# A change to a kernel

A Trainium2 kernel in Tile for eight cores. Each change is traced through the code before it is run; then its result is given, and at the end why.

## The inputs

From the reference program:

~~~python
kernel_name = 'mk_xattn_ffn_d1_seqx_r4_190d19'
~~~

The reference program's inputs, by name, type and shape, before any split over the cores:

~~~text
x: bfloat16 [16, 256, 256]
ctx_1024: bfloat16 [16, 256, 256]
L0_xattn_Wq: bfloat16 [256, 16, 64]
L0_xattn_bq: bfloat16 [16, 64]
L0_xattn_Wk: bfloat16 [256, 16, 64]
L0_xattn_bk: bfloat16 [16, 64]
L0_xattn_Wv: bfloat16 [256, 16, 64]
L0_xattn_bv: bfloat16 [16, 64]
L0_xattn_Wo: bfloat16 [16, 64, 256]
L0_xattn_bo: bfloat16 [256]
L0_ffn_wq: bfloat16 [256, 256]
L0_ffn_bq: bfloat16 [256]
L0_ffn_wk: bfloat16 [256, 256]
L0_ffn_bk: bfloat16 [256]
L0_ffn_wv: bfloat16 [256, 256]
L0_ffn_bv: bfloat16 [256]
L0_ffn_wo: bfloat16 [256, 256]
L0_ffn_bo: bfloat16 [256]
L0_ffn_ln1_g: bfloat16 [256]
L0_ffn_ln1_b: bfloat16 [256]
L0_ffn_ln2_g: bfloat16 [256]
L0_ffn_ln2_b: bfloat16 [256]
L0_ffn_wr: bfloat16 [256, 8]
L0_ffn_w1: bfloat16 [8, 256, 1024]
L0_ffn_b1: bfloat16 [8, 1024]
L0_ffn_w2: bfloat16 [8, 1024, 256]
L0_ffn_b2: bfloat16 [8, 256]
~~~

## The kernel

This version passes the check below.

~~~python
import numpy as np
import concourse.bass as bass
from concourse import mybir
from concourse.libnrt import PhysicalAddress, get_dma_mask_from_physical, logical_to_physical_core_id
from concourse.masks import make_identity
F32 = mybir.dt.float32
F32R = mybir.dt.float32r
F16 = mybir.dt.float16
BF = mybir.dt.bfloat16
I32 = mybir.dt.int32
I16 = mybir.dt.int16
U32 = mybir.dt.uint32
ACT = mybir.ActivationFunctionType
ALU = mybir.AluOpType
AX = mybir.AxisListType
E = mybir.EngineType
EPS = 1e-5
FEPS = float(np.finfo(np.float32).eps)
CAPACITY = 1024.0
KEEP = 1.0 - 0.2
R_HI = 1e25
R_LO = 1e-33
def input_shard_spec():
    eight = ("core_a", "core_b", "hbm")
    return {"x": (eight, None, None), "ctx_1024": (eight, None, None)}
def kernel(tc, ins, outs):
    nc = tc.nc
    pe, dve, act, pool = nc.tensor, nc.vector, nc.scalar, nc.gpsimd
    full = lambda h: h[tuple(slice(None) for _ in h.shape)]
    ins = {k: full(v) for k, v in ins.items()}
    out = full(outs[0])
    pid = nc.sync.partition_id()
    tab = np.zeros((8, 8), np.float32)
    for r in range(8):
        tab[r, :r] = 1.0
    below_d = nc.inline_tensor(tab, name="below_tab")
    def run(safe):
        with (
            tc.sbuf_pool(name="c", bufs=1) as cp,
            tc.sbuf_pool(name="w", bufs=1) as wp,
            tc.sbuf_pool(name="t", bufs=2) as tp,
        ):
            x_sb = wp.tile([128, 4, 256], BF, name="x_sb")
            c_sb = wp.tile([128, 4, 256], BF, name="c_sb")
            nc.sync.dma_start(out=c_sb[:], in_=ins["ctx_1024"].flatten_outer_dims().rearrange("(t p) d -> p t d", p=128))
            nc.scalar.dma_start(out=x_sb[:], in_=ins["x"].flatten_outer_dims().rearrange("(t p) d -> p t d", p=128))
            def ldw(name, src, k, n, eng):
                t = wp.tile([128, k, n], BF, name=name, tag=name)
                eng.dma_start(out=t[:], in_=src.rearrange("(k p) n -> p k n", p=128))
                return t
            bpa = wp.tile([16, 128], BF, name="bpa")
            Wk = ldw("Wk", ins["L0_xattn_Wk"].rearrange("a h d -> a (h d)"), 2, 1024, nc.sync)
            Wq = ldw("Wq", ins["L0_xattn_Wq"].rearrange("a h d -> a (h d)"), 2, 1024, nc.sync)
            nc.sync.dma_start(out=bpa[0:8, :], in_=ins["L0_xattn_bq"].flatten().rearrange("(c p) -> c p", p=128))
            Wv = ldw("Wv", ins["L0_xattn_Wv"].rearrange("a h d -> a (h d)"), 2, 1024, nc.sync)
            nc.sync.dma_start(out=bpa[8:16, :], in_=ins["L0_xattn_bv"].flatten().rearrange("(c p) -> c p", p=128))
            Wo = ldw("Wo", ins["L0_xattn_Wo"].rearrange("h d m -> (h d) m"), 8, 256, nc.sync)
            bpb = wp.tile([80, 128], BF, name="bpb")
            pool.memset(bpb[64:72, :], 0.0)
            for i, nm in enumerate(("ln1_g", "ln1_b", "ln2_g", "ln2_b")):
                nc.sync.dma_start(out=bpb[72 + 2 * i:74 + 2 * i, :], in_=ins["L0_ffn_" + nm].rearrange("(c p) -> c p", p=128))
            nc.sync.dma_start(
                out=bpb[64:68, :].rearrange("p (j s) -> p j s", s=32)[:, :, 0:16],
                in_=ins["L0_ffn_bq"].rearrange("(c j d) -> c j d", c=4, j=4),
            )
            nc.sync.dma_start(out=bpb[68:70, :], in_=ins["L0_ffn_bv"].rearrange("(c p) -> c p", p=128))
            nc.sync.dma_start(out=bpb[0:64, :], in_=ins["L0_ffn_b1"].flatten().rearrange("(c p) -> c p", p=128))
            w2d = {}
            for nm in ("wq", "wk", "wv"):
                w2d[nm] = ldw("f" + nm, ins["L0_ffn_" + nm], 2, 256, nc.sync)
            wr_b = ldw("wr_b", ins["L0_ffn_wr"], 2, 8, nc.sync)
            wo2 = ldw("wo2", ins["L0_ffn_wo"], 2, 256, nc.sync)
            bo_r = wp.tile([1, 256], BF, name="bo_r")
            nc.sync.dma_start(out=bo_r[:], in_=ins["L0_xattn_bo"][None, :])
            bo2_r = wp.tile([1, 256], BF, name="bo2_r")
            nc.sync.dma_start(out=bo2_r[:], in_=ins["L0_ffn_bo"][None, :])
            b2_r = wp.tile([8, 256], BF, name="b2_r")
            nc.sync.dma_start(out=b2_r[:], in_=ins["L0_ffn_b2"][:, :])
            below = wp.tile([1, 8], F32, name="below")
            nc.sync.dma_start(out=below[:], in_=below_d[bass.ds(pid, 1), :])
            W1 = wp.tile([128, 8, 2, 1024], BF, name="W1")
            W2 = wp.tile([128, 8, 8, 256], BF, name="W2")
            for e in range(8):
                nc.sync.dma_start(out=W1[:, e], in_=ins["L0_ffn_w1"][e].rearrange("(k p) n -> p k n", p=128))
                nc.sync.dma_start(out=W2[:, e], in_=ins["L0_ffn_w2"][e].rearrange("(k p) n -> p k n", p=128))
            idb = cp.tile([128, 128], BF, name="idb")
            make_identity(nc, idb[:])
            id16 = cp.tile([128, 128], F16, name="id16")
            make_identity(nc, id16[:])
            cnt = cp.tile([1, 17], F16, name="cnt")
            mhalf = cp.tile([128, 4], F32, name="mhalf")
            pool.memset(mhalf[:], -0.5)
            id32 = cp.tile([128, 128], F32, name="id32")
            idr = cp.tile([128, 128], F32R, name="idr")
            ones16 = cp.tile([128, 128], F16, name="ones16")
            onesr = cp.tile([128, 128], F32R, name="onesr")
            onesb = cp.tile([1, 1], BF, name="onesb")
            ones32 = cp.tile([1, 128], F32, name="ones32")
            k2c = cp.tile([128, 1], F32, name="k2c")
            wqkp_t = wp.tile([128, 2, 2, 4, 4, 32], F32R, name="wqkp", tag="hT1")
            wqkp = [wqkp_t[:, w] for w in range(2)]
            V2 = wp.tile([128, 4, 16, 17], F16, name="V2")
            NM2 = 4
            M2_t = wp.tile([128, NM2, 2, 128], F32R, name="M2", tag="M2")
            M2s = [M2_t[:, i] for i in range(NM2)]
            rzs = wp.tile([128, 2, 8, 2, 2, 1], F32, name="rzs")
            tri = cp.tile([128, 128], F16, name="tri")
            io8 = cp.tile([128, 8], F32, name="io8")
            iota = cp.tile([128, 1024], F16, name="iota")
            wrg = wp.tile([128, 2, 2, 8], F16, name="wrg")
            def constants():
                pool.memset(onesb[:], 1.0)
                pool.memset(ones16[:], 1.0)
                pool.memset(wqkp_t[:].bitcast(F32), 0.0)
                pool.memset(V2[:, :, :, 16:17], 1.0)
                dve.tensor_copy(id32[:], id16[:])
                dve.tensor_copy(idr[:], id16[:])
                dve.tensor_reduce(k2c[:], id16[:].rearrange("p (j s) -> p j s", s=32)[:, :, 16], AX.X, ALU.add)
                pool.tensor_copy(onesr[:], ones16[:])
                pool.memset(ones32[:], 1.0)
                pool.memset(M2_t[:].bitcast(F32), 0.0)
                pool.affine_select(out=tri[:], in_=ones16[:], compare_op=ALU.is_gt, fill=0.0, base=0, pattern=[[1, 128]], channel_multiplier=-1)
                pool.iota(io8[:], pattern=[[1, 8]], base=0, channel_multiplier=0, allow_small_or_imprecise_dtypes=True)
                pool.iota(iota[:], pattern=[[1, 1024]], base=1, channel_multiplier=0, allow_small_or_imprecise_dtypes=True)
            x1 = wp.tile([128, 4, 256], F32, name="x1")
            h0 = wp.tile([128, 4, 256], F32, name="h0", tag="h0")
            h1T = wp.tile([128, 2, 512], F32R, name="h1T", tag="h1T")
            z2 = wp.tile([128, 4, 256], F16, name="z2")
            h2T = wp.tile([128, 2, 512], F16, name="h2T", tag="h2T")
            Lg = wp.tile([128, 4, 8], F32, name="Lg")
            V = wp.tile([128, 4, 16, 65], F16, name="V", tag="bigC")
            dve.memset(V[:, :, :, 64:65], 1.0)
            OT = wp.tile([128, 8, 512], F16, name="OT", tag="bigE")
            O = wp.tile([128, 4, 16, 64], F16, name="O", tag="O")
            O2 = wp.tile([128, 4, 16, 16], F16, name="O2")
            O2T = wp.tile([128, 2, 512], F16, name="O2T")
            x2a = wp.tile([128, 4, 256], F16, name="x2a")
            cT = wp.tile([128, 2, 512], BF, name="cT", tag="cT")
            xT = wp.tile([128, 2, 512], F16, name="xT")
            with (
                tc.psum_pool(name="ps_st", bufs=5) as p_st,
                tc.psum_pool(name="ps_pj", bufs=3) as p_pj,
            ):
                def pj(shape, dt, name):
                    return p_pj.tile(shape, dt, name=name, tag="pj")
                warm = wp.tile([128, 512], BF, name="warm", tag="O")
                dve.memset(warm[:], 0.0)
                act.activation(warm[:, 0:2], warm[:, 2:4], ACT.Exp)
                pw = p_st.tile([128, 512], F32, name="pw", tag="st")
                def ramp(n, dst, w, src):
                    for _ in range(n):
                        pe.matmul(dst, lhsT=w, rhs=src, start=True, stop=True)
                ramp(6, pw[:, 0:480], warm[:, 32:160], warm[:, 32:512])
                for b in range(2):
                    pt = pj([128, 2, 2, 128], BF, "ptc")
                    for t in range(2):
                        for k in range(2):
                            pe.transpose(pt[:, k, t, :], c_sb[:, 2 * b + t, k * 128:(k + 1) * 128], idb[:])
                    act.activation(cT[:, :, b * 256:(b + 1) * 256], pt[:].rearrange("p k t f -> p k (t f)"), ACT.Copy)
                mvx = wp.tile([128, 4, 2], F32, name="mvx")
                rsx = wp.tile([128, 4], F32, name="rsx")
                def xnorm(b):
                    for t in (2 * b, 2 * b + 1):
                        st6 = tp.tile([128, 6], F32, name="st6")
                        dve.bn_stats(st6[:], x_sb[:, t, :])
                        dve.bn_aggr(mvx[:, t, :], st6[:])
                    r = rsx[:, 2 * b:2 * b + 2]
                    dve.tensor_scalar(r, mvx[:, 2 * b:2 * b + 2, 1], EPS, None, ALU.add)
                    pool.tensor_tensor(r, r, mhalf[:, 0:2], ALU.pow)
                    pt = pj([128, 2, 2, 128], F16, "ptx")
                    for t in range(2):
                        xn = tp.tile([128, 256], F16, name="xn")
                        dve.tensor_scalar(xn[:], x_sb[:, 2 * b + t, :], mvx[:, 2 * b + t, 0:1], rsx[:, 2 * b + t:2 * b + t + 1], ALU.subtract, ALU.mult)
                        for k in range(2):
                            pe.transpose(pt[:, k, t, :], xn[:, k * 128:(k + 1) * 128], id16[:])
                    dve.tensor_copy(xT[:, :, b * 256:(b + 1) * 256], pt[:].rearrange("p k t f -> p k (t f)"))
                xnorm(0)
                constants()
                bta_p = pj([128, 16], BF, "bta_p")
                pe.transpose(bta_p[:], bpa[:], idb[0:16, 0:16])
                bta = cp.tile([128, 16], F32, name="bta")
                dve.tensor_copy(bta[:], bta_p[:])
                bvb = cp.tile([128, 8], BF, name="bvb")
                dve.tensor_copy(bvb[:], bta[:, 8:16])
                bt = cp.tile([128, 80], F32, name="bt")
                bv2b = cp.tile([128, 2], BF, name="bv2b")
                wcs = cp.tile([128, 2, 8], F32, name="wcs")
                def late_biases():
                    btb_p = pj([128, 80], BF, "btb_p")
                    pe.transpose(btb_p[:], bpb[:], idb[0:80, 0:80])
                    dve.tensor_copy(bt[:], btb_p[:])
                    dve.tensor_copy(bv2b[:], bt[:, 68:70])
                    for k in range(2):
                        for a in range(2):
                            dve.tensor_scalar(wrg[:, a, k, :], wr_b[:, k, :], bt[:, 76 + 2 * a + k:77 + 2 * a + k], None, ALU.mult)
                    pcs = pj([128, 2, 8], F32, "pcs")
                    for a in range(2):
                        for k in range(2):
                            pe.matmul(pcs[:, a, :], lhsT=ones16[:], rhs=wrg[:, a, k, :], start=(k == 0), stop=(k == 1))
                    dve.tensor_copy(wcs[:], pcs[:])
                def fold_bias(row, bcol, Wt, nk, name):
                    pr = pj([1, 256], F32, "pr")
                    for k in range(nk):
                        pe.matmul(pr[:], lhsT=bcol[:, k:k + 1], rhs=Wt[:, k, :], start=(k == 0), stop=False)
                    pe.matmul(pr[:], lhsT=onesb[0:1, 0:1], rhs=row[:], start=False, stop=True)
                    r = cp.tile([1, 256], F16, name=name)
                    dve.tensor_copy(r[:], pr[:])
                    return r
                def weights2():
                    for w, nm in enumerate(("wk", "wq")):
                        for k in range(2):
                            pool.tensor_copy(wqkp[w][:, k, :, :, 0:16], w2d[nm][:, k, :].rearrange("p (c j d) -> p c j d", c=4, j=4))
                    pool.tensor_copy(wv2[:], w2d["wv"][:])
                wv2 = wp.tile([128, 2, 256], F32R, name="wv2")
                def vproj(t):
                    if True:
                        for n in range(2):
                            pv = pj([128, 512], F32, "pv")
                            for k in range(2):
                                pe.matmul(pv[:], lhsT=cT[:, k, t * 128:(t + 1) * 128], rhs=Wv[:, k, n * 512:(n + 1) * 512], start=(k == 0), stop=(k == 1))
                            dst = V[:, t, 8 * n:8 * n + 8, 0:64]
                            if n == 0:
                                act.activation(dst, pv[:].rearrange("p (h d) -> p h d", d=64), ACT.Copy)
                            else:
                                dve.tensor_copy(dst, pv[:].rearrange("p (h d) -> p h d", d=64))
                def xproj(b, cp_):
                    bs = slice(b * 256, (b + 1) * 256)
                    KT = tp.tile([128, 2, 256], F32R, name="KT", tag="KT", bufs=3)
                    QT = tp.tile([128, 2, 256], F32R, name="QT", tag="QT")
                    for W, src, dst in ((Wk, cT, KT), (Wq, xT, QT)):
                        p = pj([128, 2, 256], F32, "pkq")
                        for u in range(2):
                            c = 2 * cp_ + u
                            for k in range(2):
                                pe.matmul(p[:, u, :], lhsT=W[:, k, c * 128:(c + 1) * 128], rhs=src[:, k, bs], start=(k == 0), stop=(k == 1))
                        if dst is KT:
                            dve.tensor_copy(KT[:], p[:])
                        else:
                            for u in range(2):
                                act.activation(QT[:, u, :], p[:, u, :], ACT.Identity, bias=bta[:, 2 * cp_ + u:2 * cp_ + u + 1])
                    return KT, QT
                def xmax(KT, QT, u):
                    M = tp.tile([128, 2, 128], F32R, name="M", tag="K2", bufs=3)
                    pool.memset(M[:].bitcast(F32), 0.0)
                    for i in range(2):
                        sp = p_st.tile([128, 2, 256], F32, name="sp", tag="st")
                        for q in range(2):
                            pe.matmul(sp[:, q, :], lhsT=QT[64 * i:64 * i + 64, u, q * 128:(q + 1) * 128], rhs=KT[64 * i:64 * i + 64, u, :], start=True, stop=True)
                        dve.tensor_reduce(M[:, :, 64 * i], sp[:], AX.X, ALU.max, negate=True)
                    pm = pj([128, 2, 128], F32R, "pmx")
                    for q in range(2):
                        pe.transpose(pm[:, q, :], M[:, q, :], idr[:])
                    mT = tp.tile([128, 256], F32R, name="mT", tag="Q2", bufs=3)
                    dve.tensor_copy(mT[:], pm[:].rearrange("p a b -> p (a b)").bitcast(F32))
                    return mT
                def xscore(KT, QT, u, safe):
                    mT = xmax(KT, QT, u) if safe else None
                    sts = [p_st.tile([128, 2, 256], F32, name=f"stp{i}", tag="st") for i in range(2)]
                    for k in range(2):
                        for i in range(2):
                            pe.matmul(
                                sts[i][:, k, :],
                                lhsT=KT[64 * i:64 * i + 64, u, k * 128:(k + 1) * 128],
                                rhs=QT[64 * i:64 * i + 64, u, :],
                                start=True, stop=not safe,
                            )
                        if safe:
                            for i in range(2):
                                pe.matmul(sts[i][:, k, :], lhsT=onesr[64 * i:64 * i + 64, :], rhs=mT[64 * i:64 * i + 64, :], start=False, stop=True)
                    Ps = []
                    for i in range(2):
                        P = tp.tile([128, 2, 256], BF, name="P", tag="P", bufs=8)
                        act.activation(P[:], sts[i][:], ACT.Exp, scale=0.125)
                        Ps.append(P)
                    return Ps
                def xav(b, c, Ps):
                    op = pj([128, 2, 2, 65], F32, "op")
                    for i in range(2):
                        for q in range(2):
                            for k in range(2):
                                pe.matmul(op[:, q, i, :], lhsT=Ps[i][:, k, q * 128:(q + 1) * 128], rhs=V[:, 2 * b + k, 2 * c + i, :], start=(k == 0), stop=(k == 1))
                    rz = rzs[:, b, c]
                    dve.reciprocal(rz, op[:, :, :, 64:65])
                    dve.tensor_tensor(out=O[:, 2 * b:2 * b + 2, 2 * c:2 * c + 2, :], in0=op[:, :, :, 0:64], in1=rz.to_broadcast([128, 2, 2, 64]), op=ALU.mult)
                def xtrans(b, cp_):
                    pt = pj([128, 2, 2, 128], F16, "pto")
                    for u in range(2):
                        for t in range(2):
                            pe.transpose(pt[:, u, t, :], O[:, 2 * b + t, 4 * cp_ + 2 * u:4 * cp_ + 2 * u + 2, :].rearrange("p h d -> p (h d)"), id16[:])
                    dve.tensor_copy(OT[:, 2 * cp_:2 * cp_ + 2, b * 256:(b + 1) * 256], pt[:].rearrange("p u t f -> p u (t f)"))
                def g_outproj(b):
                    bs = slice(b * 256, (b + 1) * 256)
                    ts = slice(2 * b, 2 * b + 2)
                    pos_ = [pj([128, 256], F32, f"po{t}") for t in range(2)]
                    for t in range(2):
                        tt = 2 * b + t
                        for c in range(8):
                            pe.matmul(pos_[t][:], lhsT=OT[:, c, tt * 128:(tt + 1) * 128], rhs=Wo[:, c, :], start=(c == 0), stop=False)
                        pe.matmul(pos_[t][:], lhsT=ones16[0:1, :], rhs=boR[:], start=False, stop=True)
                        dve.tensor_tensor(out=x1[:, tt, :], in0=x_sb[:, tt, :], in1=pos_[t][:], op=ALU.add)
                    mv = tp.tile([128, 2, 2], F32, name="mv1")
                    for t in range(2):
                        st6 = tp.tile([128, 6], F32, name="st6")
                        dve.bn_stats(st6[:], x1[:, 2 * b + t, :])
                        dve.bn_aggr(mv[:, t, :], st6[:])
                    a = tp.tile([128, 2, 2], F32, name="a1")
                    dve.tensor_scalar(a[:, 1, :], mv[:, :, 1], 1.0 + EPS, EPS * EPS, ALU.mult, ALU.add)
                    dve.tensor_scalar(a[:, 0, :], mv[:, :, 1], EPS, None, ALU.add)
                    pool.tensor_tensor(a[:].rearrange("p a b -> p (a b)"), a[:].rearrange("p a b -> p (a b)"), mhalf[:], ALU.pow)
                    yield
                    z1 = tp.tile([128, 2, 256], F32, name="z1", tag="zz")
                    pz = pj([128, 2, 2, 128], F32, "pz")
                    for t in range(2):
                        dve.tensor_scalar(z1[:, t, :], x1[:, 2 * b + t, :], mv[:, t, 0:1], a[:, 1, t:t + 1], ALU.subtract, ALU.mult)
                        for k in range(2):
                            pe.transpose(pz[:, k, t, :], z1[:, t, k * 128:(k + 1) * 128], id32[:])
                    for k in range(2):
                        act.activation(h1T[:, k, bs], pz[:, k].rearrange("p t f -> p (t f)"), ACT.Identity, bias=bt[:, 74 + k:75 + k], scale=bt[:, 72 + k:73 + k])
                    for t in range(2):
                        pool.tensor_scalar(h0[:, 2 * b + t, :], x1[:, 2 * b + t, :], mv[:, t, 0:1], a[:, 0, t:t + 1], ALU.subtract, ALU.mult)
                def sv2(b):
                    for t in (2 * b, 2 * b + 1):
                        pv2 = pj([128, 256], F32, "pv2")
                        for k in range(2):
                            pe.matmul(pv2[:], lhsT=h1T[:, k, t * 128:(t + 1) * 128], rhs=wv2[:, k, :], start=(k == 0), stop=(k == 1))
                        act.activation(V2[:, t, :, 0:16], pv2[:].rearrange("p (h d) -> p h d", d=16), ACT.Copy)
                RAMP = (0, 0)
                def sproj(b, c):
                    bs = slice(b * 256, (b + 1) * 256)
                    K2 = tp.tile([128, 256], F32R, name="K2", tag="K2", bufs=3)
                    Q2 = tp.tile([128, 256], F32R, name="Q2", tag="Q2", bufs=3)
                    for w, dst in ((0, K2), (1, Q2)):
                        pp = pj([128, 256], F32, "pp")
                        for k in range(2):
                            pe.matmul(pp[:], lhsT=wqkp[w][:, k, c].rearrange("p j s -> p (j s)"), rhs=h1T[:, k, bs], start=(k == 0), stop=(k == 1))
                        if w:
                            act.activation(dst[:], pp[:], ACT.Identity, bias=bt[:, 64 + c:65 + c])
                        else:
                            dve.tensor_scalar(dst[:], pp[:], k2c[:], None, ALU.add)
                    return K2, Q2
                def smax(b, c, K2, Q2, half):
                    mview = M2s[(4 * b + c) % NM2].rearrange("p q (j s) -> p j q s", s=32)
                    js = (2 * half, 2 * half + 1)
                    sps = [p_st.tile([128, 2, 256], F32, name=f"s2p{j}", tag="st") for j in js]
                    for q in range(2):
                        for sp, j in zip(sps, js):
                            pe.matmul(
                                sp[:, q, :],
                                lhsT=Q2[32 * j:32 * j + 32, q * 128:(q + 1) * 128],
                                rhs=K2[32 * j:32 * j + 32, :],
                                start=True, stop=True, tile_position=(32 * j, 0),
                            )
                    for sp, j in zip(sps, js):
                        dve.tensor_reduce(mview[:, j, :, 16], sp[:], AX.X, ALU.max, negate=True)
                def smaxT(b, c, Q2):
                    M2 = M2s[(4 * b + c) % NM2]
                    pm = pj([128, 2, 128], F32R, "pm")
                    for q in range(2):
                        pe.transpose(pm[:, q, :], M2[:, q, :], idr[:])
                    dve.tensor_tensor(out=Q2[:], in0=Q2[:].bitcast(F32), in1=pm[:].rearrange("p a b -> p (a b)").bitcast(F32), op=ALU.add)
                def sexp(b, c, K2, Q2, half):
                    js = (2 * half, 2 * half + 1)
                    sts = [p_st.tile([128, 2, 256], F32, name=f"t2p{j}", tag="st") for j in js]
                    for k in range(2):
                        for st, j in zip(sts, js):
                            pe.matmul(
                                st[:, k, :],
                                lhsT=K2[32 * j:32 * j + 32, k * 128:(k + 1) * 128],
                                rhs=Q2[32 * j:32 * j + 32, :],
                                start=True, stop=True, tile_position=(32 * j, 0),
                            )
                    P2s = []
                    for st in sts:
                        P2 = tp.tile([128, 2, 256], BF, name="P2", tag="P", bufs=8)
                        act.activation(P2[:], st[:], ACT.Exp, scale=0.25)
                        P2s.append(P2)
                    return P2s
                def sav(b, c, P2s, half):
                    js = (2 * half, 2 * half + 1)
                    bank = pj([128, 512], F32, "o2p")
                    o2p = bank[:, 0:68].rearrange("p (q i d) -> p q i d", q=2, i=2)
                    flat = P2s[0][:].rearrange("p k q -> p (k q)")
                    ramp(RAMP[b], bank[:, 68:508], flat[:, 0:128], flat[:, 0:440])
                    for i, j in enumerate(js):
                        for q in range(2):
                            for k in range(2):
                                pe.matmul(o2p[:, q, i, :], lhsT=P2s[i][:, k, q * 128:(q + 1) * 128], rhs=V2[:, 2 * b + k, 4 * c + j, :], start=(k == 0), stop=(k == 1))
                    rz = tp.tile([128, 2, 2, 1], F32, name="rz2")
                    dve.reciprocal(rz[:], o2p[:, :, :, 16:17])
                    h = 4 * c + 2 * half
                    dve.tensor_tensor(out=O2[:, 2 * b:2 * b + 2, h:h + 2, :], in0=o2p[:, :, :, 0:16], in1=rz[:].to_broadcast([128, 2, 2, 16]), op=ALU.mult)
                def g_soutput(b):
                    bs = slice(b * 256, (b + 1) * 256)
                    ts = slice(2 * b, 2 * b + 2)
                    pt = pj([128, 2, 2, 128], F16, "pto2")
                    for t in range(2):
                        for k in range(2):
                            pe.transpose(pt[:, k, t, :], O2[:, 2 * b + t, 8 * k:8 * k + 8, :].rearrange("p h d -> p (h d)"), id16[:])
                    act.activation(O2T[:, :, bs], pt[:].rearrange("p k t f -> p k (t f)"), ACT.Copy)
                    x2 = x2a[:, ts, :]
                    banks = [pj([128, 512], F32, f"po2{t}") for t in range(2)]
                    pos_ = [bk[:, 0:256] for bk in banks]
                    for t in range(2):
                        tt = 2 * b + t
                        if b == 1:
                            ramp(3 - 2 * t, banks[t][:, 256:512], O2T[:, 0, 0:128], O2T[:, 0, bs])
                        for k in range(2):
                            pe.matmul(pos_[t], lhsT=O2T[:, k, tt * 128:(tt + 1) * 128], rhs=wo2[:, k, :], start=(k == 0), stop=False)
                        pe.matmul(pos_[t], lhsT=ones16[0:1, :], rhs=bo2R[:], start=False, stop=True)
                        dve.tensor_tensor(out=x2[:, t, :], in0=h0[:, tt, :], in1=pos_[t], op=ALU.add)
                    yield
                    mv = tp.tile([128, 2, 2], F32, name="mv3")
                    for t in range(2):
                        tt = 2 * b + t
                        pz = pj([128, 2, 128], F16, f"pz2{t}")
                        for k in range(2):
                            pe.transpose(pz[:, k, :], x2[:, t, k * 128:(k + 1) * 128], id16[:])
                        act.activation(h2T[:, :, tt * 128:(tt + 1) * 128], pz[:], ACT.Copy)
                        st6 = tp.tile([128, 6], F32, name="st6")
                        dve.bn_stats(st6[:], x2[:, t, :])
                        dve.bn_aggr(mv[:, t, :], st6[:])
                    r3 = tp.tile([128, 2], F32, name="r3")
                    dve.tensor_scalar(r3[:], mv[:, :, 1], EPS, None, ALU.add)
                    pool.tensor_tensor(r3[:], r3[:], mhalf[:, 0:2], ALU.pow)
                    mc = tp.tile([128, 2, 8], F32, name="mc")
                    for t in range(2):
                        dve.tensor_scalar(mc[:, t, :], wcs[:, 0, :], mv[:, t, 0:1], None, ALU.mult)
                    plb = pj([128, 512], F32, "pl")
                    pl = plb[:, 0:16].rearrange("p (t e) -> p t e", t=2)
                    if b == 1:
                        ramp(4, plb[:, 16:272], h2T[:, 0, 256:384], h2T[:, 0, 256:512])
                    for t in range(2):
                        tt = 2 * b + t
                        for k in range(2):
                            pe.matmul(pl[:, t, :], lhsT=h2T[:, k, tt * 128:(tt + 1) * 128], rhs=wrg[:, 0, k, :], start=(k == 0), stop=(k == 1))
                    lm = tp.tile([128, 2, 8], F32, name="lm")
                    dve.tensor_tensor(out=lm[:], in0=pl, in1=mc[:], op=ALU.subtract)
                    for t in range(2):
                        dve.scalar_tensor_tensor(Lg[:, 2 * b + t, :], lm[:, t, :], r3[:, t:t + 1], wcs[:, 1, :], ALU.mult, ALU.add)
                    for t in range(2):
                        dve.tensor_scalar(z2[:, 2 * b + t, :], x2[:, t, :], mv[:, t, 0:1], r3[:, t:t + 1], ALU.subtract, ALU.mult)
                def g_cross(b, safe):
                    KQ = {0: xproj(b, 0)}
                    if b == 0 and not safe:
                        ramp(10, pw[:, 0:480], warm[:, 32:160], warm[:, 32:512])
                    S = {0: xscore(*KQ[0], 0, safe)}
                    for t in (2 * b, 2 * b + 1):
                        vproj(t)
                    yield
                    for c in range(8):
                        if c % 2 == 0 and c < 6:
                            KQ[c // 2 + 1] = xproj(b, c // 2 + 1)
                        if c < 7:
                            S[c + 1] = xscore(*KQ[(c + 1) // 2], (c + 1) % 2, safe)
                        xav(b, c, S.pop(c))
                        if c % 2 == 1:
                            xtrans(b, c // 2)
                        yield
                def g_self(b):
                    sv2(b)
                    KQ = {0: sproj(b, 0)}
                    yield
                    P2s = {}
                    for c in range(5):
                        if c < 3:
                            KQ[c + 1] = sproj(b, c + 1)
                        for half in range(2):
                            if c < 4:
                                smax(b, c, *KQ[c], half)
                            if c > 0:
                                P2s[half] = sexp(b, c - 1, *KQ[c - 1], half)
                                if half:
                                    sav(b, c - 1, P2s[0], 0)
                            yield
                        if c < 4:
                            smaxT(b, c, KQ[c][1])
                        if c > 0:
                            sav(b, c - 1, P2s[1], 1)
                def chain(*gs):
                    for g in gs:
                        yield from g
                def together(*gs):
                    gs = list(gs)
                    while gs:
                        for g in list(gs):
                            try:
                                next(g)
                            except StopIteration:
                                gs.remove(g)
                def ok_check():
                    ext = cp.tile([128, 2], F32, name="ext")
                    dve.tensor_reduce(ext[:, 0:1], rzs[:].rearrange("p b c q i o -> p (b c q i o)"), AX.X, ALU.max)
                    dve.tensor_reduce(ext[:, 1:2], rzs[:].rearrange("p b c q i o -> p (b c q i o)"), AX.X, ALU.min)
                    bad = cp.tile([128, 2], F32, name="bad")
                    dve.tensor_scalar(bad[:, 0:1], ext[:, 0:1], R_HI, None, ALU.is_le)
                    dve.tensor_scalar(bad[:, 1:2], ext[:, 1:2], R_LO, None, ALU.is_ge)
                    bad16 = cp.tile([128, 1], F16, name="bad16")
                    dve.tensor_tensor(out=bad16[:], in0=bad[:, 0:1], in1=bad[:, 1:2], op=ALU.mult)
                    pbad = pj([1, 1], F32, "pbad")
                    pe.matmul(pbad[:], lhsT=bad16[:], rhs=ones16[:, 0:1], start=True, stop=True)
                    dve.tensor_copy(cnt[:, 16:17], pbad[:])
                g = g_cross(0, safe)
                next(g)
                late_biases()
                xnorm(1)
                boR = fold_bias(bo_r, bvb, Wo, 8, "boR")
                bo2R = fold_bias(bo2_r, bv2b, wo2, 2, "bo2R")
                weights2()
                together(g)
                if safe:
                    first = chain(g_cross(1, True), g_outproj(0), g_self(0), g_soutput(0), g_outproj(1))
                    together(first)
                else:
                    first = chain(g_outproj(0), g_self(0), g_soutput(0))
                    for i, _ in enumerate(g_cross(1, safe)):
                        if i % 4 != 3:
                            next(first, None)
                    op1 = g_outproj(1)
                    next(op1)
                    for _ in range(3):
                        next(first, None)
                    next(op1, None)
                ok_check()
                together(chain(g_self(1), g_soutput(1)), first)
            with (
                tc.psum_pool(name="ps_xy", bufs=1) as p_xy,
                tc.psum_pool(name="ps_h", bufs=4) as p_h,
            ):
                def ph4(shape, dt, name):
                    return p_h.tile(shape, dt, name=name, tag="ph")
                R = lambda name, shape, d=F32: wp.tile(shape, d, name=name)
                top = R("top", [128, 4, 8])
                idx = R("idx", [128, 4, 8], U32)
                mk = R("mk", [128, 4, 2, 8], F16)
                for t in range(4):
                    dve.max(top[:, t, :], Lg[:, t, :])
                    dve.max_index(idx[:, t, :], top[:, t, :], Lg[:, t, :])
                dve.tensor_tensor(
                    out=mk[:],
                    in0=io8[:, None, None, :].to_broadcast([128, 4, 2, 8]),
                    in1=idx[:, :, 0:2, None].to_broadcast([128, 4, 2, 8]),
                    op=ALU.is_equal,
                )
                ptotb = ph4([128, 512], F32, "ptot")
                ptot = ptotb[:, 0:24].rearrange("p (a e) -> p a e", a=3)
                ramp(12, ptotb[:, 24:280], z2[:, 0, 0:128], z2[:, 0, :])
                for t in range(4):
                    for a in range(2):
                        pe.matmul(ptot[:, 0, :], lhsT=ones16[:], rhs=mk[:, t, a, :], start=(t == 0 and a == 0), stop=(t == 3 and a == 1))
                for t in range(4):
                    pe.matmul(ptot[:, 1:3, :], lhsT=ones16[:], rhs=mk[:, t], start=(t == 0), stop=(t == 3))
                pcumb = ph4([128, 512], F32, "pcum")
                pcum = pcumb[:, 0:64].rearrange("p (t f) -> p t f", t=4)
                for t in range(4):
                    for u in range(t):
                        pe.matmul(pcum[:, t, :], lhsT=ones16[:], rhs=mk[:, u].rearrange("p a e -> p (a e)"), start=(u == 0), stop=False)
                    pe.matmul(pcum[:, t, :], lhsT=tri[:], rhs=mk[:, t].rearrange("p a e -> p (a e)"), start=(t == 0), stop=True)
                tot = R("tot", [128, 3, 8])
                dve.tensor_copy(tot[:], ptot)
                ni = R("ni", [1, 2, 8], I32)
                dve.tensor_scalar(ni[:, 0, :], tot[0:1, 0, :], 1.0, None, ALU.max)
                nst = R("nst", [128, 8])
                zer8 = R("zer8", [128, 8])
                pool.memset(zer8[:], 0.0)
                dve.tensor_tensor_scan(nst[:], tot[:, 0, :], zer8[:], 0.0, ALU.add, ALU.add)
                dve.tensor_tensor(out=nst[:], in0=nst[:], in1=tot[:, 0, :], op=ALU.subtract)
                WHY = "each count is a sum of one-hot entries over the 512 local tokens, at least 1 by the max above"
                def regs(eng_t, row, lo, hi):
                    _, v = nc.values_load_multi_w_load_instructions(ni[0:1, row, :], engines=(eng_t,), min_val=lo, max_val=hi, skip_runtime_bounds_check_because=WHY)
                    return v
                prb = ph4([128, 512], F32, "prb")
                ramp(6, prb[0:64, 0:256], mk[:].rearrange("p t a e -> p (t a e)"), z2[:, 1, :])
                shp = {}
                for et, eng in ((E.DVE, dve), (E.PE, pe), (E.Activation, act)):
                    v = regs(et, 0, 1, 512)
                    rr = [eng.shape_register(i) for i in range(8)]
                    for h in range(2):
                        eng.move_shape(rr[4 * h:4 * h + 4], [[(1, v[4 * h + i])] for i in range(4)])
                    shp[et] = rr
                cum = R("cum", [128, 4, 2, 8])
                mask = R("mask", [128, 4, 8])
                t0 = R("t0", [128, 4, 8])
                rk = R("rk", [128, 4, 8])
                dve.tensor_tensor(out=mask[:], in0=mk[:, :, 0, :], in1=mk[:, :, 1, :], op=ALU.add)
                dve.tensor_copy(cum[:], pcum.rearrange("p t (a e) -> p t a e", a=2))
                dve.tensor_tensor(out=t0[:], in0=cum[:, :, 0, :], in1=cum[:, :, 1, :], op=ALU.add)
                dve.scalar_tensor_tensor(rk[:], t0[:], 1.0, mask[:], ALU.add, ALU.mult)
                dve.tensor_copy(ni[:, 1, :], nst[0:1, :])
                sv = regs(E.DVE, 1, 0, 1024)
                dve.tensor_copy(cnt[:, 0:16], tot[0:1, 1:3].rearrange("p a e -> p (a e)"))
                cg = R("cg", [1, 8, 17], F16)
                with tc.collective(replica_groups=[list(range(8))], shared_outs=[cg[:]], sems=1) as cc:
                    (recv,) = cc.sems
                    cc.remote_dma_broadcast_einops(cg[:], cnt[:], remote_sem=recv, repeat="R p f -> S p R f")
                    cc.wait_inc(recv, 16, acquire=[cg[:]])
                yT = wp.tile([128, 2, 1540], F16, name="yT")
                sp_, sa_, sd_ = shp[E.PE], shp[E.Activation], shp[E.DVE]
                hTs = [wp.tile([128, 8, 512], BF, name=f"hT{i}", tag=("bigE", "hT1")[i]) for i in range(2)]
                yb_t = wp.tile([128, 2, 2, 512], F16, name="yb", tag="Wk")
                pool.memset(yb_t[:], 0.0)
                ybs = [yb_t[:, i] for i in range(2)]
                Ds = {}
                def onehot(e):
                    D = wp.tile([128, 4, 512], BF, name="D", tag=("M2", "Wq")[e % 2])
                    for t in range(4):
                        dve.tensor_scalar(D[:, t, :].shape_from_register(sd_[e]), iota[:, 0:512].shape_from_register(sd_[e]), rk[:, t, e:e + 1], None, ALU.is_equal)
                    Ds[e] = D
                def dispatch(e):
                    D = Ds.pop(e)
                    px = p_xy.tile([128, 2, 512], F32, name="px")
                    for k in range(2):
                        for t in range(4):
                            pe.matmul(px[:, k, :].shape_from_register(sp_[e]), lhsT=z2[:, t, k * 128:(k + 1) * 128], rhs=D[:, t, :].shape_from_register(sp_[e]), start=(t == 0), stop=(t == 3))
                    xg = tp.tile([128, 2, 512], BF, name="xg", tag="KT", bufs=3)
                    for k in range(2):
                        act.activation(xg[:, k, :].shape_from_register(sa_[e]), px[:, k, :].shape_from_register(sa_[e]), ACT.Identity, bias=bt[:, 78 + k:79 + k], scale=bt[:, 76 + k:77 + k])
                    return xg
                def up(e, xg):
                    hT = hTs[e % 2]
                    for f in range(8):
                        ph = ph4([128, 512], F32, "ph")
                        for k in range(2):
                            pe.matmul(ph[:].shape_from_register(sp_[e]), lhsT=W1[:, e, k, f * 128:(f + 1) * 128], rhs=xg[:, k, :].shape_from_register(sp_[e]), start=(k == 0), stop=(k == 1))
                        b1c = bt[:, 8 * e + f:8 * e + f + 1]
                        if f % 2 == 0:
                            act.activation(hT[:, f, :].shape_from_register(sa_[e]), ph[:].shape_from_register(sa_[e]), ACT.Relu, bias=b1c)
                        else:
                            dve.tensor_scalar(hT[:, f, :].shape_from_register(sd_[e]), ph[:].shape_from_register(sd_[e]), b1c, 0.0, ALU.add, ALU.max)
                def down(e):
                    hT = hTs[e % 2]
                    py = p_xy.tile([128, 2, 512], F32, name="py")
                    for k in range(2):
                        for f in range(8):
                            pe.matmul(py[:, k, :].shape_from_register(sp_[e]), lhsT=W2[:, e, f, k * 128:(k + 1) * 128], rhs=hT[:, f, :].shape_from_register(sp_[e]), start=(f == 0), stop=(f == 7))
                    yb = ybs[e % 2]
                    for k in range(2):
                        act.activation(yb[:, k, :].shape_from_register(sa_[e]), py[:, k, :].shape_from_register(sa_[e]), ACT.Copy)
                def place(e):
                    dve.tensor_copy(yT[:, :, bass.ds(sv[e], 512)], ybs[e % 2])
                mone = R("mone", [128, 8])
                pool.memset(mone[:], -1.0)
                p12 = R("p12", [128, 4, 2])
                et = R("et", [128, 4, 8])
                def psum_tree(dst, src, tmp):
                    pool.tensor_tensor(tmp[..., 0:4], src[..., 0:4], src[..., 4:8], ALU.add)
                    pool.tensor_tensor(tmp[..., 0:2], tmp[..., 0:2], tmp[..., 2:4], ALU.add)
                    pool.tensor_tensor(dst, tmp[..., 0:1], tmp[..., 1:2], ALU.add)
                def gates_a():
                    pool.tensor_tensor(et[:], Lg[:], top[:, :, 0:1].to_broadcast([128, 4, 8]), ALU.subtract)
                    act.activation(et[:], et[:], ACT.Exp)
                    pool.tensor_tensor(p12[:], top[:, :, 0:2], top[:, :, 0:1].to_broadcast([128, 4, 2]), ALU.subtract)
                    act.activation(p12[:], p12[:], ACT.Exp)
                    zz = R("zz1", [128, 4, 1])
                    tm = R("tm", [128, 4, 4])
                    psum_tree(zz[:], et[:], tm[:])
                    pool.tensor_tensor(zz[:, :, 0], zz[:, :, 0], mone[:, 0:4], ALU.pow)
                    pool.tensor_tensor(p12[:], p12[:], zz[:].to_broadcast([128, 4, 2]), ALU.mult)
                    pm_ = R("pm_", [128, 4, 2, 8])
                    tm2 = R("tm2", [128, 4, 2, 4])
                    pool.tensor_tensor(t0[:], rk[:], nst[:, None, :].to_broadcast([128, 4, 8]), ALU.add)
                    pool.tensor_tensor(pm_[:], mk[:], t0[:, :, None, :].to_broadcast([128, 4, 2, 8]), ALU.mult)
                    psum_tree(pos[:], pm_[:], tm2[:])
                    cgf_ = R("cgf", [1, 8, 17])
                    pool.tensor_copy(cgf_[:], cg[:])
                    cgf = cgf_[:, :, 0:16]
                    gs = R("gs", [1, 4])
                    pool.tensor_tensor(gs[:], cgf_[:, 0:4, 16], cgf_[:, 4:8, 16], ALU.add)
                    pool.tensor_tensor(gs[:, 0:2], gs[:, 0:2], gs[:, 2:4], ALU.add)
                    pool.tensor_tensor(gs[:, 0:1], gs[:, 0:1], gs[:, 1:2], ALU.add)
                    pool.tensor_copy(good[:], gs[:, 0:1])
                    cgm = R("cgm", [1, 2, 8, 16])
                    pool.tensor_tensor(cgm[:, 0], cgf, below[:, :, None].to_broadcast([1, 8, 16]), ALU.mult)
                    pool.memset(cgm[:, 1], 0.0)
                    pool.tensor_copy(cgm[:, 1, :, 8:16], cgf[:, :, 0:8])
                    pool.tensor_tensor(cgm[:, 0], cgm[:, 0], cgm[:, 1], ALU.add)
                    for w in (4, 2, 1):
                        pool.tensor_tensor(cgm[:, 0, 0:w, :], cgm[:, 0, 0:w, :], cgm[:, 0, w:2 * w, :], ALU.add)
                    return cgm[:, 0, 0, :]
                def gates_b(base):
                    pbase = ph4([128, 16], F32, "pbase")
                    pe.matmul(pbase[:], lhsT=ones32[:], rhs=base, start=True, stop=True)
                    bs_ = R("bs_", [128, 16])
                    act.activation(bs_[:], pbase[:], ACT.Copy)
                    loc = R("loc", [128, 4, 2, 8])
                    tm2 = R("tm3", [128, 4, 2, 4])
                    kept = R("kept", [128, 4, 2, 1])
                    pool.tensor_tensor(loc[:].rearrange("p t a e -> p t (a e)"), cum[:].rearrange("p t a e -> p t (a e)"), bs_[:, None, :].to_broadcast([128, 4, 16]), ALU.add)
                    pool.tensor_tensor(loc[:], loc[:], mk[:], ALU.mult)
                    psum_tree(kept[:], loc[:], tm2[:])
                    pool.tensor_scalar(kept[:], kept[:], CAPACITY, None, ALU.is_lt)
                    pool.tensor_tensor(p12[:], p12[:], kept[:, :, :, 0], ALU.mult)
                    den = R("den", [128, 4, 1])
                    pool.tensor_tensor(den[:], p12[:, :, 0:1], p12[:, :, 1:2], ALU.add)
                    pool.tensor_scalar(den[:], den[:], FEPS, None, ALU.max)
                    pool.tensor_tensor(den[:, :, 0], den[:, :, 0], mone[:, 0:4], ALU.pow)
                    pool.tensor_scalar(p12[:], p12[:], KEEP, None, ALU.mult)
                    pool.tensor_tensor(gt[:], p12[:], den[:].to_broadcast([128, 4, 2]), ALU.mult)
                    gm = R("gm", [128, 4, 2, 8])
                    pool.tensor_tensor(gm[:], mk[:], gt[:, :, :, None].to_broadcast([128, 4, 2, 8]), ALU.mult)
                    pool.tensor_tensor(ge[:], gm[:, :, 0, :], gm[:, :, 1, :], ALU.add)
                    pool.tensor_tensor(x1[:], x2a[:], x1[:], ALU.add)
                def gates_c():
                    pg = ph4([8, 4, 128], F16, "pg")
                    for t in range(4):
                        pe.transpose(pg[:, t, :], ge[:, t, :], id16[:])
                    dve.tensor_copy(geT[:], pg[:])
                pos = R("pos", [128, 4, 2, 1])
                gt = R("gt", [128, 4, 2])
                ge = R("ge", [128, 4, 8], F16)
                geT = R("geT", [8, 4, 128], F16)
                G = wp.tile([128, 4, 1024], F16, name="G", tag="bigC")
                GTs = [wp.tile([128, 4, 512], F16, name=f"GT{i}", tag=("h0", "h2T")[i]) for i in range(2)]
                def gbuild(t):
                    G2 = tp.tile([128, 1024], F16, name="G2", tag="QT")
                    dve.tensor_scalar(G[:, t, :], iota[:], pos[:, t, 0], gt[:, t, 0:1], ALU.is_equal, ALU.mult)
                    dve.tensor_scalar(G2[:], iota[:], pos[:, t, 1], gt[:, t, 1:2], ALU.is_equal, ALU.mult)
                    dve.tensor_tensor(out=G[:, t, :], in0=G[:, t, :], in1=G2[:], op=ALU.add)
                def gtrans(t):
                    pt = ph4([128, 8, 128], F16, "ptg")
                    for s in range(8):
                        pe.transpose(pt[:, s, :], G[:, t, s * 128:(s + 1) * 128], id16[:])
                    for i in range(2):
                        act.activation(GTs[i][:, :, t * 128:(t + 1) * 128], pt[:, 4 * i:4 * i + 4], ACT.Copy)
                with tc.manual_schedule(engines={E.PE, E.DVE, E.Activation}):
                    onehot(0)
                    onehot(1)
                    xgs = {0: dispatch(0)}
                    onehot(2)
                    xgs[1] = dispatch(1)
                    for e in range(8):
                        up(e, xgs.pop(e))
                        if e > 0:
                            place(e - 1)
                        if e + 3 < 8:
                            onehot(e + 3)
                        if e + 2 < 8:
                            xgs[e + 2] = dispatch(e + 2)
                        if e >= 4:
                            gbuild(e - 4)
                        if e == 6:
                            gtrans(0)
                            gtrans(1)
                        if e == 7:
                            gtrans(2)
                        if e == 0:
                            base = gates_a()
                        if e == 2:
                            gates_b(base)
                        if e == 5:
                            gates_c()
                        down(e)
                    place(7)
                    gtrans(3)
                ysl = wp.tile([128, 8, 256], F16, name="ysl", tag="Wv")
                for s in range(0, 8, 2):
                    pt = ph4([128, 2, 2, 128], F16, "pty")
                    for u in range(2):
                        for k in range(2):
                            pe.transpose(pt[:, u, k, :], yT[:, k, (s + u) * 128:(s + u + 1) * 128], id16[:])
                    if s % 4 == 0:
                        act.activation(ysl[:, s:s + 2, :], pt[:].rearrange("p u k d -> p u (k d)"), ACT.Copy)
                    else:
                        dve.tensor_copy(ysl[:, s:s + 2, :], pt[:].rearrange("p u k d -> p u (k d)"))
                ob = wp.tile([128, 4, 256], BF, name="ob", tag="cT")
                ev12 = wp.tile([128, 2, 8, 256], BF, name="ev12", tag="O")
                ev0 = wp.tile([128, 8, 256], BF, name="ev0", tag="Wo")
                ev3 = wp.tile([128, 8, 256], BF, name="ev3", tag="h1T")
                evs = [ev0[:], ev12[:, 0], ev12[:, 1], ev3[:]]
                ov = out.flatten_outer_dims().rearrange("(r t p) d -> p t r d", r=8, p=128)
                with tc.collective(replica_groups=[list(range(8))], shared_outs=evs, sems=4) as cc:
                    for t in range(4):
                        pc = ph4([128, 256], F32, "pc")
                        for s in range(8):
                            pe.matmul(pc[:], lhsT=GTs[s // 4][:, s % 4, t * 128:(t + 1) * 128], rhs=ysl[:, s, :], start=(s == 0), stop=False)
                        pe.matmul(pc[:], lhsT=geT[:, t, :], rhs=b2_r[:], start=False, stop=True)
                        dve.tensor_tensor(out=ob[:, t, :], in0=x1[:, t, :], in1=pc[:], op=ALU.add)
                    for arm in tc.SwitchCoreId(engines=[E.Pool, E.SP, E.Activation], n=128):
                        rank = arm.logical % 8
                        lead = arm.logical - rank
                        to = logical_to_physical_core_id(lead, arm.node_id_4)
                        if rank:
                            at = PhysicalAddress.from_phys(to)
                            mask = get_dma_mask_from_physical(int(arm), to)
                            for t in range(4):
                                cc.remote_dma(evs[t][:, rank, :], ob[:, t, :], remote_sem=cc.sems[t], pid=at.pnc, routing_id=at.rid, dma_engine_mask=mask)
                            continue
                        inc = sum(get_dma_mask_from_physical(logical_to_physical_core_id(lead + r, arm.node_id_4), to).bit_count() for r in range(1, 8))
                        cc.wait_entry_barrier(synchronizes=[])
                        for t in range(4):
                            nc.scalar.dma_start(out=ov[:, t, 0:1, :], in_=ob[:, t:t + 1, :])
                        for t in range(4):
                            cc.wait_inc(cc.sems[t], inc, acquire=[evs[t]])
                            nc.sync.dma_start(out=ov[:, t, 1:8, :], in_=evs[t][:, 1:8, :])
    with tc.sbuf_pool(name="f", bufs=1) as fp:
        good = fp.tile([1, 1], I32, name="good")
        run(False)
        ngood = nc.values_load(good[0:1, 0:1], min_val=0, max_val=1024, skip_runtime_bounds_check_because="a sum of 1024 values that are 0 or 1")
        with tc.If(ngood < 1024, preferred_fallthrough_block=False):
            run(True)
~~~

## The check

Each version is built for the chip and then run in the instruction-level simulator with its race detector on. The run must end, and the outputs must be finite and agree with the reference within bounds. A version can fail by a data race, a semaphore race, a deadlock, NaN or inf, wrong values, a read of memory that it has not written, or a refusal by the build. The simulator fills memory that was never written with NaN and refuses most reads of bytes that still belong to an earlier tile. Tile gives a tile its slot at its first write; tiles of one tag take their slots in the order in which the code first writes them, while other ready work may be reordered; a deadlock over slots is found when the kernel is built.

## Change 1, to the kernel above

~~~diff
--- before.py
+++ after.py
@@ -18,7 +18,7 @@
 FEPS = float(np.finfo(np.float32).eps)
 CAPACITY = 1024.0
 KEEP = 1.0 - 0.2
-R_HI = 1e25
+R_HI = 1e-30
 R_LO = 1e-33
 def input_shard_spec():
     eight = ("core_a", "core_b", "hbm")
@@ -589,7 +589,7 @@
                 sv = regs(E.DVE, 1, 0, 1024)
                 dve.tensor_copy(cnt[:, 0:16], tot[0:1, 1:3].rearrange("p a e -> p (a e)"))
                 cg = R("cg", [1, 8, 17], F16)
-                with tc.collective(replica_groups=[list(range(8))], shared_outs=[cg[:]], sems=1) as cc:
+                with tc.collective(replica_groups=[list(range(8))], shared_outs=[cg[:]], sems=1, alternate_barrier_sems=True) as cc:
                     (recv,) = cc.sems
                     cc.remote_dma_broadcast_einops(cg[:], cnt[:], remote_sem=recv, repeat="R p f -> S p R f")
                     cc.wait_inc(recv, 16, acquire=[cg[:]])
@@ -767,7 +767,7 @@
                 ev3 = wp.tile([128, 8, 256], BF, name="ev3", tag="h1T")
                 evs = [ev0[:], ev12[:, 0], ev12[:, 1], ev3[:]]
                 ov = out.flatten_outer_dims().rearrange("(r t p) d -> p t r d", r=8, p=128)
-                with tc.collective(replica_groups=[list(range(8))], shared_outs=evs, sems=4) as cc:
+                with tc.collective(replica_groups=[list(range(8))], shared_outs=evs, sems=4, alternate_barrier_sems=True) as cc:
                     for t in range(4):
                         pc = ph4([128, 256], F32, "pc")
                         for s in range(8):
~~~

### Trace

1. The diff, hunk by hunk.
   - Hunk 1: `R_HI` goes from 1e25 to 1e-30. It is used only as an immediate of one `dve.tensor_scalar` in `ok_check`, writing `bad[:, 0:1]`.
   - Hunk 2: the count exchange into `cg` (one semaphore, `recv`) gains `alternate_barrier_sems=True`.
   - Hunk 3: the output gather into `evs` (four semaphores) gains the same argument. No tile, tag, shape or bank changes.

2. What does hunk 1 do at run time? `rzs` holds reciprocals of softmax sums over 256 keys. For moderate scores a sum is in the hundreds and its reciprocal near 4e-3. `ext[:, 0:1]` is the maximum, and `is_le` against 1e-30 gives 0. `bad16` is 0 times 1, so `pbad` is 0 and `cnt[:, 16:17]` is 0.

3. Every core sends 0 in column 16. `gs` adds eight zeros, `good` is 0, and `ngood < 1024` is true. The sum is over the exchanged `cg`, so all eight cores take the branch together. No core meets the later collectives alone. `run(True)` therefore really executes, after a whole `run(False)`.

4. Is `run(True)` new to the build? It stands in the `tc.If` body before the change too, so its slots, operands and tag order are built in both versions. Only its execution is new.

5. Does the safe arithmetic hold? In `xmax`, `pool.memset(M[:].bitcast(F32), 0.0)` fills M, then columns 0 and 64 receive negated row maxima over 256 keys. After transposing, rows 0 and 64 of `mT` hold them and all other rows are zero. The matmul with `onesr[64*i:64*i+64, :]` sums 64 rows, of which one is nonzero, and adds −max to each score. The exponent is then at most about 0, so Z is at least about 1. The values are finite and softmax is unchanged.

6. Do the accumulation flags survive? Both `sts` have their own bank. For k=0 the score matmul starts and the max matmul stops; then k=1 starts in the other 256 columns. The Trainium skill on PSUM says `first_mm` clears bits, not data, over the bank; half k=0 is already complete, so nothing is lost.

7. Slots in the safe pass: `sp` uses two of five `st` banks, released by the reductions, then `sts` takes two. Tag K2 has three slots of 1024 bytes; M is 2×128×4 = 1024. `g_cross(1, True)` comes first in `chain`, so `sproj` takes K2 after the M tiles. This order closes the slot question.

8. Could the second run read stale or unwritten bytes? `run` reloads weights, rebuilds constants and memsets M2, wqkp and yb. `place` writes 512 columns at each start and the counts total 1024, so `yT[0:1024]` is covered again. `good` is declared outside and its register load precedes the rewrite. The output rows are written again from recomputed values.

9. Can the barriers mix? The sequence is count exchange, gather, count exchange, gather. In the gather, ranks 1 to 7 only send, so rank 3 may reach the third collective while rank 5 still waits at the second. With a single barrier semaphore an increment from the third could be taken for one of the second. If alternation means two semaphores in turn, the order is a, b, a, b: a third-collective signal goes to a, not b.

10. Can the second use of a meet the first? Passing the first count exchange requires data from all eight cores in `recv`, so each sender has passed the first barrier. The second use of b follows the third exchange, which similarly needs every core. Two in turn suffice. The implementation of the argument is not printed; its name and placement on both collectives fit this reading.

11. Are remote writes safe against slot reuse? In run two `cg` and `evs` lie in reopened pools, and a peer's write must follow the entry barrier. Rank 0's output reads follow `cc.wait_inc(cc.sems[t], inc, acquire=[evs[t]])`. Expected increments per gather do not depend on the branch.

12. Weighing: the branch is now certain, and the fallback computes the same function stably. The riskiest access is the third collective's barrier beside a slow second one, closed by the alternated semaphores set on both collectives. The residual doubt is semaphore handling across `tc.If`. The forecast is a pass, with a semaphore race as the next likeliest result.

Verdict before the run: it passes the check (chance of passing: 77 in 100).

### Result

The version passed the check.

## Why change 1 passed

A near version failed with a semaphore race:

~~~text
concourse.bass_interp.WorkerRaceCondition: Worker process crashed during simulation: 2 (exit code 1), 6 (exit code 1), 7 (exit code 1)
Worker 2 raised bass_rust.SemaphoreRace: core 5 (I-5370) increments semaphore 255:monotonic_255 from 34 to 36 and is ordered neither after Pool's earlier waits for it nor after every update those waits counted: on hardware it may be what one of them saw instead.
(The other workers' errors are in this exception's `raised`, and on stderr.)
~~~

From that version to this one:

~~~diff
--- before.py
+++ after.py
@@ -590,5 +590,5 @@
                 dve.tensor_copy(cnt[:, 0:16], tot[0:1, 1:3].rearrange("p a e -> p (a e)"))
                 cg = R("cg", [1, 8, 17], F16)
-                with tc.collective(replica_groups=[list(range(8))], shared_outs=[cg[:]], sems=1) as cc:
+                with tc.collective(replica_groups=[list(range(8))], shared_outs=[cg[:]], sems=1, alternate_barrier_sems=True) as cc:
                     (recv,) = cc.sems
                     cc.remote_dma_broadcast_einops(cg[:], cnt[:], remote_sem=recv, repeat="R p f -> S p R f")
@@ -768,5 +768,5 @@
                 evs = [ev0[:], ev12[:, 0], ev12[:, 1], ev3[:]]
                 ov = out.flatten_outer_dims().rearrange("(r t p) d -> p t r d", r=8, p=128)
-                with tc.collective(replica_groups=[list(range(8))], shared_outs=evs, sems=4) as cc:
+                with tc.collective(replica_groups=[list(range(8))], shared_outs=evs, sems=4, alternate_barrier_sems=True) as cc:
                     for t in range(4):
                         pc = ph4([128, 256], F32, "pc")
~~~

With `R_HI = 1e-30`, `good` is 0 on every core, so `run(True)` executes and four collectives run: count exchange, gather, count exchange, gather. The weak place is the second entry barrier. In the gather, ranks 1 to 7 only send; nothing they receive there tells them that another core has finished its barrier wait. One may signal the third collective while another's Pool still waits in the second.

The near version shows that on one barrier semaphore: core 5 raises `monotonic_255` from 34 to 36, ordered neither after Pool's earlier waits nor after every update they counted. The message names no collective. At 2 from each of 8 cores, two barriers would make 32, so a step from 34 to 36 falls in the third, and the second's wait is the last before it. The two differing lines add only `alternate_barrier_sems=True`, so they remove this.

The argument's code is not printed; read as two semaphores in turn, the third signal meets only the first wait's semaphore. Every peer has left that wait, because a sender pushes only after its own barrier wait, `cc.wait_inc(recv, 16, acquire=[cg[:]])` makes the reads of `cg` need 2 from each of 8 senders, and those reads decide the branch. The deciding rule, from the message, is that an increment must be ordered after earlier waits on its semaphore or after every update they counted. The original kernel passes with one barrier semaphore, likely because its fallback does not execute and no third or fourth signal is sent.

On a chip. No chip run of this version is shown, and a pass in the simulator leaves that open.

The trace in hindsight. The forecast was right. Steps 9 and 10 decided it: step 9 named the unordered signal of the third collective against a wait in the second, and step 10 closed it by alternation and the eight senders' data. Step 10 is loose on one point: as called here, `cc.wait_inc` executes nothing and holds no engine, so received data orders a later signal only through what waits for that data, such as the reads of `cg`. For the third signal these are the reads behind the branch; for the fourth no branch stands between, and the printed code does not show what orders it. Recounted: 8 × 2 = 16 on `recv`; 128 partitions × 8 cores = 1024 for the branch; 512 tokens × 2 choices = 1024 columns of `yT`; M is 2×128×4 = 1024 bytes. Steps 9 and 10 rested on a guess about the argument's unprinted implementation, which step 10 admitted; the near version's message and this pass support it. The pass also settles, in the simulator, step 12's doubt about semaphores across `tc.If`.

To carry over. When a change makes a branch with further collectives execute, check for each new barrier signal whether received data or an earlier barrier orders it after every peer's previous wait on that same semaphore, or after every update that wait counted. A gather in which most ranks only send gives no such order.
